# A change to a kernel

A Trainium2 kernel in raw Bass. Each change is traced through the code before it is run; then its result is given, and at the end why.

## The inputs

From the reference program:

~~~python
kernel_name = 'mk_decoder_postln_d1_seqx_r4_99ec3c'
~~~

The reference program's inputs, by name, type and shape:

~~~text
x: float32 [4, 1024, 256]
ctx_768: float32 [4, 64, 192]
mask_BxS2_bf1: bool [4, 64]
L0_attn_norm1_w: float32 [256]
L0_attn_norm2_w: float32 [256]
L0_attn_in_proj_w: float32 [1024, 256]
L0_attn_in_proj_b: float32 [1024]
L0_attn_conv_w: float32 [512, 1, 4]
L0_attn_conv_b: float32 [512]
L0_attn_x_proj_w: float32 [96, 512]
L0_attn_dt_proj_w: float32 [512, 64]
L0_attn_dt_proj_b: float32 [512]
L0_attn_A_log: float32 [512, 16]
L0_attn_D_ssm: float32 [512]
L0_attn_out_proj_w: float32 [256, 512]
L0_attn_out_proj_b: float32 [256]
L0_attn_proj_write_w: float32 [256, 256]
L0_attn_proj_read_w: float32 [256, 256]
L0_attn_decay: float32 []
L0_xattn_Wq: float32 [256, 256]
L0_xattn_Wk: float32 [192, 256]
L0_xattn_Wv: float32 [192, 256]
L0_xattn_Wo: float32 [256, 256]
L0_ffn_Wg: float32 [256, 8]
L0_ffn_bg: float32 [8]
L0_ffn_W1: float32 [8, 256, 1024]
L0_ffn_b1: float32 [8, 1024]
L0_ffn_W2: float32 [8, 1024, 256]
L0_ffn_b2: float32 [8, 256]
L0_ffn_gamma: float32 [256]
L0_ffn_beta: float32 [256]
~~~

## The kernel

This version passes the check below. Parts that the changes do not touch are left out, as marked.

~~~python
from contextlib import ExitStack
import numpy as np
import concourse.bass as bass
from concourse import mybir
ALU = mybir.AluOpType
ACT = mybir.ActivationFunctionType
AX = mybir.AxisListType
F32 = mybir.dt.float32
BF16 = mybir.dt.bfloat16
I32 = mybir.dt.int32
U32 = mybir.dt.uint32
U8 = mybir.dt.uint8
P = 128
# ... lines 14 to 19 left out
RING = 4
BANK = 512
# ... lines 22 to 27 left out
def decoder_layer(nc, x, ctxT, ctx_mask, norm1_w, norm2_w, in_wT, in_b, conv_w, conv_b, xp_wT, dt_wT, dt_b,
                  A_log, D_ssm, out_wT, out_b, write_wT, read_wT, decay, Wq, Wk, Wv, Wo,
                  Wg, bg, W1, b1, W2, b2, gamma, beta, out):
    B, T, D = x.shape
# ... lines 32 to 35 left out
    CD, M = ctxT.shape[1], ctxT.shape[2]
    HEADS = 16
    HD = D // HEADS
    E = Wg.shape[1]
    HID = W1.shape[2]
    TT = T // P
    KD = D // P
    KI = DI // P
    HALF = T // 2
    JT = HALF // P
    JS = JT - 1
    KH = HID // P
    CH = B * T // BANK
    NT = B * T // P
# ... lines 50 to 62 stand in the diff
        return b * PER_A + (OFF_A[stage] + j)
    def job_d(b, stage, j):
        return b * PER_D + (SETUP_D + OFF_D[stage] + j)
    def bank_a(stage, j):
        return (OFF_A[stage] + j) % RING
    def bank_d(stage, j):
        return (OFF_D[stage] + j) % RING
    END_A, END_D = B * PER_A, SETUP_D + B * PER_D
    FEWEST = 2 * B * T // P
    TILES = FEWEST + 2 * E
    STEPS = B * T // P
    ROUNDER = 1.5 * 2.0 ** 23
    LEAD = 3
    with ExitStack() as ctx:
        def sb(name, shape, dt=F32):
            return ctx.enter_context(nc.sbuf_tensor(name, shape, dt))
        def sem(name):
            return ctx.enter_context(nc.semaphore(name))
        psA = ctx.enter_context(nc.psum_tensor("psA", [P, RING, BANK], F32))
        psD = ctx.enter_context(nc.psum_tensor("psD", [P, RING, BANK], F32))
        c_dram = nc.dram_tensor("c_dram", (2 * B * 2 * NS, T // 2), F32, kind="Internal").ap()
# ... lines 84 to 86 left out
        ident = sb("ident", [P, P])
# ... lines 88 to 92 left out
        write_w_sb = sb("write_w_sb", [P, KD, D])
        read_w_sb = sb("read_w_sb", [P, KD, D])
# ... lines 95 to 106 left out
        strip = sb("strip", [P, T])
        kT = sb("kT", [P, KD, B, M])
        vdup = sb("vdup", [P, B, D])
# ... lines 110 to 112 left out
        mask_u8 = sb("mask_u8", [1, B, M], U8)
        mask_row = sb("mask_row", [1, B, M], BF16)
        mask_ones = sb("mask_ones", [1, P], BF16)
        mean_sq = sb("mean_sq", [P, JT])
        inv_rms = sb("inv_rms", [P, 2, JT])
        rt = sb("rt", [P, TT])
        rs = sb("rs", [P, TT])
        stats = sb("stats", [P, TT, 6])
        aggr = sb("aggr", [P, TT, 2])
        bc = sb("bc", [P, 2, JT, 2 * NS])
# ... lines 123 to 134 left out
        def carve(n):
            at[0] += n
            assert at[0] <= WORDS, at
            return arena[:, at[0] - n:at[0]]
        def by_token(words):
            return words.rearrange("p (t d) -> p t d", d=D)
        def by_ring(words):
            return words.rearrange("p (r t) -> p r t", t=HALF)
        def by_half(words):
            return words.rearrange("p (u r t) -> p u r t", u=2, t=HALF)
        xin = carve(2 * TT * D).rearrange("p (u t d) -> p u t d", u=2, d=D)
        gate = by_ring(carve(KI * HALF))
        yT_flat = carve(JT * DI)
        yT = yT_flat.rearrange("p (t d) -> p t d", d=DI)
        zeros = yT_flat[:, 0:4 * D]
        xnT = by_half(carve(2 * KD * HALF))
        xm = by_ring(carve(KI * HALF))
        xd = carve(HALF)
        dt = by_half(carve(2 * KI * HALF))
        soft_e = by_ring(carve(KI * HALF))
        dtu = soft_e
        soft_ln_flat = carve(KI * HALF)
        soft_ln = by_ring(soft_ln_flat)
        unused = by_token(soft_ln_flat)
        series = by_ring(carve(2 * HALF))
        is_small = carve(KI * HALF // 4).bitcast(U8).rearrange("p (r t) -> p r t", r=KI)
        uT = carve(2 * JT * DI).rearrange("p (u j d) -> p u j d", u=2, j=JT)
        carve(14)
        c_rows = by_ring(carve(4 * HALF))
        carve(2)
        da_ring = by_ring(carve(6 * HALF))
        h_ring = by_ring(carve(8 * HALF))
        g_flat = carve(2 * JT * DI)
        g = g_flat.rearrange("p (u j d) -> p u j d", u=2, j=JT)
        y_flat = carve(2 * KI * P)
        y = y_flat.rearrange("p (u k t) -> p u k t", u=2, k=KI)
        xn = by_token(y_flat)
        o2_tile = by_token(carve(2 * D))
        at[0] = 2 * TT * D
        base = by_token(carve(TT * D))
        x2_out = by_token(carve(TT * D))
        oT = carve(KD * (T + 1)).rearrange("p (k t) -> p k t", k=KD)
# ... lines 177 to 183 stand in the diff
        att = carve(2 * D).rearrange("p (u d) -> p u d", u=2)
        kblk = carve(KD * 8 * M).rearrange("p (k h m) -> p k h m", k=KD, h=8)
        vblk = carve(HEADS * VW).rearrange("p (q r d) -> p q r d", r=2, d=VW)
        o2 = by_token(carve(TT * D))
        at[0] = 0
        x2 = carve(NT * D).rearrange("p (t d) -> p t d", d=D)
        ys = carve(TILES * D).rearrange("p (t d) -> p t d", d=D)
        ys_flat = ys.rearrange("p t d -> p (t d)")
        x2T = ys_flat[:, 0:NT * D].rearrange("p (k t) -> p k t", k=KD)
        picked = ys_flat[:, 0:2 * NT * D].rearrange("p (r t d) -> p r t d", r=2, d=D)
        w1_sb = carve(2 * KD * HID).rearrange("p (u k f) -> p u k f", u=2, k=KD)
        w2_sb = carve(2 * KH * D).rearrange("p (u k f) -> p u k f", u=2, k=KH)
        b1_sb = carve(2 * HID).rearrange("p (u f) -> p u f", u=2)
        b2_sb = carve(2 * D).rearrange("p (u f) -> p u f", u=2)
# ... lines 198 to 204 left out
        tile_in, stage = write_w_sb[:, 0, :], write_w_sb[:, 1, :]
        token_now = read_w_sb[:, 1, 0:1].bitcast(U32)
# ... lines 207 to 213 left out
        over = write_w_sb[:, 0, :].rearrange("p (e j) -> p e j", e=E)
        steps = write_w_sb[:, 1, :].rearrange("p (e j) -> p e j", e=E)
        steps_i = read_w_sb[:, 1, :].bitcast(I32).rearrange("p (e j) -> p e j", e=E)
# ... lines 217 to 219 left out
        count = read_w_sb[:, 0, 0:E]
        ends = read_w_sb[:, 0, E:2 * E]
        firsts = read_w_sb[:, 0, 2 * E:3 * E]
        bound = sb("bound", [P, E + 1], I32)
        slot = sb("slot", [P, 2, NT], U32)
        below = sb("below", [P, P])
        wg_sb = sb("wg_sb", [P, KD, E])
        bg_sb = sb("bg_sb", [P, E])
        expert_id = sb("expert_id", [P, E])
        expert_i = sb("expert_i", [P, E], I32)
        gamma_sb = sb("gamma_sb", [P, D])
        beta_sb = sb("beta_sb", [P, D])
        fstats = strip[:, 0:12 * TT].rearrange("p (u t c) -> p u t c", u=2, c=6)
        faggr = strip[:, 12 * TT:16 * TT].rearrange("p (u t c) -> p u t c", u=2, c=2)
        frt = strip[:, 16 * TT:20 * TT].rearrange("p (u r t) -> p u r t", u=2, r=2)
        acc = picked[:, 0]
# ... lines 236 to 241 stand in the diff
        o2_again = sem("o2_again")
        o2_stored = [sem("o2_stored0"), sem("o2_stored1")]
        halo_ready = sem("halo_ready")
        halo_kept = sem("halo_kept")
        tap_ready = sem("tap_ready")
        x_again = sem("x_again")
        bg_full = sem("bg_full")
        bg_by_act, bg_by_dve = sem("bg_by_act"), sem("bg_by_dve")
        opened = sem("opened")
        act_full, act_drained = sem("act_full"), sem("act_drained")
        dve_full, dve_drained = sem("dve_full"), sem("dve_drained")
        consts_step = sem("consts_step")
        consts_ready = sem("consts_ready")
# ... lines 255 to 290 left out
        ln_stats = sem("ln_stats")
# ... lines 292 to 316 left out
        picked_in = [sem(f"picked_in{q}") for q in range(B)]
# ... lines 318 to 329 left out
        GROUPS = B // 2
# ... lines 331 to 356 left out
        for g0 in range(GROUPS):
            for slot_at in range(-1, ITEMS + 1):
                for r in range(CHUNKS):
                    for name, times, shift, by, later in STAGES:
                        if r in times and 0 <= slot_at + shift < ITEMS:
# ... lines 362 to 365 left out
                            bg_at[name, g0 * ITEMS + slot_at + shift, times.index(r)] = (len(bg_jobs), len(drained_by[by]))
# ... lines 367 to 393 left out
        def score_job(t, n):
            return order_d.index(("score", t, n))
        def out_job(t):
            return order_d.index(("out", t, 0))
        def probs_job(t, n):
            return order_a.index(("probs", t, n))
        def heads_job(t):
            return order_a.index(("heads", t, 0))
# ... lines 402 to 406 left out
        turn_order = [(k, 2 * q + half) for q in batch_order for half in range(2) for k in range(KD)]
        assert CH == 2 * B and x2_out.offset == x2[:, NT - TT:NT, :].offset
        block = ctx.enter_context(nc.Block())
        loads = [
# ... lines 411 to 414 left out
            (write_w_sb[:, :, :], write_wT.rearrange("(k p) f -> p k f", p=P)),
            (read_w_sb[:, :, :], read_wT.rearrange("(k p) f -> p k f", p=P)),
# ... lines 417 to 435 left out
        ] + [(ctx_sb[:, :, b, r * M:(r + 1) * M], ctxT[b].rearrange("(c p) m -> p c m", p=CP))
             for b in range(B) for r in range(2)]
# ... lines 438 to 449 left out
        def _(sp):
# ... lines 451 to 465 left out
            def keep_o2(i, j):
                u, q, m, h = item_at(i % ITEMS)
                sp.wait_ge(bg_by_dve, taken("mo", i, j))
                sp.dma_start(o2_dram[u, h * JT + j], o2_tile[:, j % 2, :]).then_inc(o2_stored[j % 2], 16)
            for g0 in range(GROUPS):
                i0 = g0 * ITEMS
                store_c(i0)
                for v in range(ITEMS * NS):
# ... lines 474 to 479 left out
                    if n < JT - 1 and q - 2 >= 4:
# ... lines 481 to 485 left out
                    sp.dma_start(c_rows[:, v % C_SLOTS, :], c_dram[i * NS + n:i * NS + n + 1, :].broadcast_to([P, HALF]))\
                      .then_inc(c_loaded[v % C_SLOTS], 16)
                for j in range(1, JT):
                    keep_o2(i0 + ITEMS - 2, j)
                for j in range(JT):
                    keep_o2(i0 + ITEMS - 1, j)
                for u in range(2):
# ... lines 493 to 496 left out
                    else:
                        sp.wait_ge(act_drained, job_a(b - 1, "oT", 2 * KD) + RING)
# ... lines 499 to 506 left out
                    if b + 2 < B:
# ... lines 508 to 514 left out
            sp.wait_ge(x2_stored, 16 * B)
            sp.wait_ge(ln_done, B * 2 * TT)
            sp.dma_start(x2[:, 2 * TT:3 * TT, :], x2_dram[2 * TT:3 * TT].rearrange("t p d -> p t d")).then_inc(x2_middle, 16)
            keep_x2(B - 1)
# ... lines 519 to 521 left out
            tiles = sp.value_load(bound[0:1, E:E + 1], min_val=FEWEST, max_val=TILES)
            with sp.Fori(0, tiles + 1) as i:
# ... lines 524 to 529 left out
            for q in range(B):
                sp.wait_ge(fin_step, FIN_PER * (q + 1))
                sp.dma_start(out_v[:, q * TT:(q + 1) * TT, :], acc[:, q * TT:(q + 1) * TT, :]).then_inc(stored, 16)
            sp.wait_ge(stored, 16 * B)
        @block.gpsimd
        def _(pool):
            pool.memset(zeros[:, :], 0.0).then_inc(consts_ready, 1)
            pool.memset(ident[:, :], 0.0).then_inc(consts_step, 1)
# ... lines 538 to 541 left out
            pool.iota(iota_i, pattern=[[1, T]], base=-1, channel_multiplier=-1).then_inc(consts_ready, 1)
# ... lines 543 to 546 left out
            pool.affine_select(out=ident[:, :], in_=ident[:, :], compare_op=ALU.not_equal, fill=1.0, base=0,
# ... lines 548 to 558 left out
            pool.affine_select(out=strip[:, :], in_=strip[:, :], compare_op=ALU.is_ge, fill=0.0, base=-1,
                               pattern=[[1, T]], channel_multiplier=-1).then_inc(consts_ready, 1)
            for g0 in range(GROUPS):
                i0 = g0 * ITEMS
                def add_bias(i):
                    u, q, m, h = item_at(i - i0)
                    rows = xin[:, u, h * JT:(h + 1) * JT, :]
                    pool.tensor_tensor(rows, rows, out_b_sb[:, :].unsqueeze(1).broadcast_to([P, JT, D]), ALU.add)\
                        .then_inc(xb_ready, 1)
                def normalise(i):
# ... lines 569 to 573 left out
                    if i - 3 >= i0:
                        pool.wait_ge(bg_full, filled("mo", i - 3, JT - 1))
                    pool.wait_ge(inverse, 2 * (i + 1))
                    for j in range(JT):
                        pool.tensor_scalar(xn[:, j, :], xin[:, u, h * JT + j, :],
# ... lines 579 to 595 left out
                def weigh_c(c):
                    q, n, f = chunk(c)
                    v = c // KI
                    if f == 0:
                        pool.wait_ge(c_loaded[v % C_SLOTS], 16 * (g0 * ITEMS * NS // C_SLOTS + v // C_SLOTS + 1))
                        u, layer_half, m, h = item_at(q)
                        if h == 0:
                            pool.wait_ge(scanned, g0 * RUN + c + KI)
                            first = c % H_SLOTS
                            pool.tensor_copy(carry[:, u, n, :].unsqueeze(2),
                                             h_ring[:, first:first + KI, HALF - 1:HALF]).then_inc(carried, 1)
                            pool.wait_ge(carried, (g0 * 4 + m * 2 + u) * NS + n + 1)
                    pool.wait_ge(scanned, g0 * RUN + c + 1)
                    pool.tensor_tensor(h_ring[:, c % H_SLOTS, :], h_ring[:, c % H_SLOTS, :],
                                       c_rows[:, v % C_SLOTS, :], ALU.mult).then_inc(c_weighed, 1)
                pool.wait_ge(w_loaded, LOADED)
                for c in range(-2 * CHUNKS, RUN + TAIL):
# ... lines 613 to 621 left out
                    if p is not None and r in CUBIC:
                        soften(i0 + p, CUBIC.index(r))
                for u in range(2):
                    b = g0 * 2 + u
                    pool.wait_ge(x_again, b * 16 + 16)
                    if u == 0:
                        pool.wait_ge(bg_by_dve, taken("mo", i0 + ITEMS - 1, JT - 1))
# ... lines 629 to 635 left out
            pool.wait_ge(ln_done, B * 2 * TT)
# ... lines 637 to 641 left out
            pool.wait_ge(x2_stored, 16 * (B + 1))
            pool.wait_ge(dve_drained, END_D + 7 + RING)
# ... lines 644 to 669 left out
            for e in range(E - 2, E):
                tiles = keep_results(e)
            pool.wait_ge(y_stored, tiles * 16)
# ... lines 673 to 678 left out
        def _(act):
            for dst, src in loads[1::2]:
                act.dma_start(dst, src).then_inc(w_loaded, 16)
            act.sem_inc(act_drained, RING)
# ... lines 683 to 692 left out
            def drain(job, bank, dst, width=BANK, func=ACT.Copy, **kw):
                act.wait_ge(act_full, job + 1)
                act.activation(dst, psA[:, bank, 0:width], func, **kw).then_inc(act_drained, 1)
            def turned(b, stage, dst, scale=None, shift=0, halves_first=True):
                for j in range(2 * KD):
                    k, half = (j % KD, j // KD) if halves_first else (j // 2, j % 2)
                    kw = {} if scale is None else {"scale": scale[:, k:k + 1]}
                    drain(job_a(b, stage, j), bank_a(stage, j),
                          dst[:, k, shift + half * HALF:shift + (half + 1) * HALF], **kw)
            def root_of(dst, src, scale, ready, eps=0):
                act.wait_ge(*ready)
                act.activation(dst, src, ACT.Sqrt, scale=scale, bias=eps_sb[:, eps:eps + 1]).then_inc(root, 1)
            for g0 in range(GROUPS):
# ... lines 706 to 709 left out
                def square(i, j):
# ... lines 711 to 716 left out
                    act.activation(unused[:, j, :], xin[:, u, h * JT + j, :], ACT.Square, accum_out=mean_sq[:, j:j + 1])\
                       .then_inc(squares, 1)
                def log_rms(i):
                    act.wait_ge(squares, JT * (i + 1))
                    act.activation(inv_rms[:, 0, :], mean_sq[:, :], ACT.Ln, scale=1.0 / D, bias=eps_sb[:, 0:1]).then_inc(inverse, 1)
                def find_rms(i):
                    if i > 0:
                        act.wait_ge(normed, JT * i)
                    act.wait_ge(inverse, 2 * i + 1)
                    act.activation(inv_rms[:, 1, :], inv_rms[:, 0, :], ACT.Exp, scale=-0.5).then_inc(inverse, 1)
                def keep_y(i, f):
# ... lines 728 to 730 left out
                    act.activation(yT[:, :, f * P:(f + 1) * P], psA[:, f, :].rearrange("p (t c) -> p t c", t=JT), ACT.Copy)\
# ... lines 732 to 786 left out
                for c in range(-2 * CHUNKS, RUN + TAIL):
# ... lines 788 to 793 left out
                    if k is not None and r in KEEP_Y:
                        keep_y(i0 + k, KEEP_Y.index(r))
                    if p2 is not None and r in SQUARE:
                        square(i0 + p2, SQUARE.index(r))
                    if p is not None and r - 1 in XNT:
                        j = XNT.index(r - 1)
# ... lines 800 to 802 left out
                    if p is not None and r - 1 in IN:
                        last_tap(i0 + p, IN.index(r - 1))
                    if s is not None and r - 1 in GATE:
                        f = GATE.index(r - 1)
                        if f == 0 and s >= 1:
                            act.wait_ge(bg_by_dve, taken("turn", i0 + s - 1, JT - 1))
# ... lines 809 to 817 left out
                    if p is not None and r - 1 in BCT:
                        i = i0 + p
                        act.wait_ge(bg_full, filled("bcT", i, 0))
                        act.activation(bc[:, p % 2, :, :], psD[:, bg_bank("bcT", i, 0), 0:JT * 2 * NS]
                                       .rearrange("p (t c) -> p t c", t=JT), ACT.Copy).then_inc(bg_by_act, 1)
                    if p is not None and r - 1 in Z:
                        decline(i0 + p, Z.index(r - 1))
# ... lines 825 to 828 left out
                    if r == LOGS:
                        if p is not None:
                            logarithms(i0 + p)
                        if p2 is not None:
                            log_rms(i0 + p2)
                    if p2 is not None and r == RMS:
                        find_rms(i0 + p2)
                    if p is not None and r - 1 in UT:
                        i, f = i0 + p, UT.index(r - 1)
                        act.wait_ge(bg_full, filled("uT", i, f))
                        act.activation(uT[:, p % 2, :, f * P:(f + 1) * P], psD[:, bg_bank("uT", i, f), :]
                                       .rearrange("p (t c) -> p t c", t=JT), ACT.Copy).then_inc(bg_by_act, 1)
                for u in range(2):
                    b = g0 * 2 + u
# ... lines 843 to 850 stand in the diff
                        for n in range(2):
                            act.wait_ge(dve_drained, job_d(b, "score", score_job(t, n)) + 1 + RING)
                            act.activation(prob[:, t % 4, n, :], prob[:, t % 4, n, :], ACT.Exp).then_inc(expo, 1)
                    exps(0)
                    exps(1)
                    for t in range(TT + 2):
                        if t < TT:
                            for n in range(2):
                                j = probs_job(t, n)
                                drain(job_a(b, "probs", j), bank_a("probs", j), probT[:, t % 4, n, :])
                        if t + 2 < TT:
                            exps(t + 2)
                        if t >= 2:
                            j = heads_job(t - 2)
                            act.wait_ge(act_full, job_a(b, "probs", j) + 1)
                            act.activation(attT[:, :, (t - 2) * P:(t - 1) * P], psA[:, bank_a("probs", j), 0:KD * P]
                                           .rearrange("p (k t) -> p k t", k=KD), ACT.Copy).then_inc(act_drained, 1)
                    root_of(rt[:, :], aggr[:, :, 1], 1.0, (ln_stats, b * (4 * TT) + 4 * TT))
            for j, (k, c) in enumerate(turn_order):
                drain(END_A + j, j % RING, x2T[:, k, c * BANK:(c + 1) * BANK])
# ... lines 871 to 873 left out
            def tile_turned(i):
                act.wait_ge(tileT_full, i + 2)
                act.activation(tileT, psA[:, 0, 0:KD * P].rearrange("p (k t) -> p k t", k=KD), ACT.Copy)\
# ... lines 877 to 894 left out
            for q in range(B):
# ... lines 896 to 900 left out
        def _(pe):
            def claim_a(job):
                pe.wait_ge(act_drained, job + 1)
            def claim_d(job):
                pe.wait_ge(dve_drained, job + 1)
            def turn(b, stage, src, ready=None, first=0):
                for j in range(2 * KD):
                    k, half = j % KD, j // KD
                    if ready is not None and k == 0:
                        pe.wait_ge(ready, first + (half + 1) * JT)
                    claim_a(job_a(b, stage, j))
                    for t in range(JT):
                        mm = pe.transpose(psA[:, bank_a(stage, j), t * P:(t + 1) * P],
                                          src[:, half * JT + t, k * P:(k + 1) * P], ident[:, :])
                    mm.then_inc(act_full, 1)
            def product(out_ap, pairs):
                for i, (lhs, rhs) in enumerate(pairs):
                    mm = pe.matmul(out_ap, lhs, rhs, start=i == 0, stop=i == len(pairs) - 1)
                return mm
            def token_rows(bank, ps, t0, lhs, rhs, tiles):
                for r in range(2):
                    mm = product(ps[:, bank, r * D:(r + 1) * D],
                                 [(lhs[:, k, (t0 + r) * P:(t0 + r + 1) * P], rhs[:, k, :]) for k in range(tiles)])
                return mm
            pe.wait_ge(w_loaded, LOADED)
            pe.wait_ge(consts_ready, CONSTS)
            for m in range(KD):
                claim_d(m)
                product(psD[:, m, 0:B * M].rearrange("p (b m) -> p b m", b=B),
                        [(wk_sb[:, c, m * P:(m + 1) * P], ctx_sb[:, c, :, 0:M]) for c in range(2)])\
                    .then_inc(dve_full, 1)
            for j in range(B // 2):
                claim_d(KD + j)
                for r in range(2):
# ... lines 935 to 940 stand in the diff
                    q = bg_at[name, i, j][0]
                    if q >= 2:
                        by, count, time = bg_jobs[q - 2]
                        pe.wait_ge(bg_by_act if by == "act" else bg_by_dve, count)
                def turn_y(i, j):
                    pe.wait_ge(y_kept, (i + 1) * KI)
                    claim_bg("turn", i, j)
                    for f in range(KI):
                        mm = pe.transpose(psD[:, bg_bank("turn", i, j), f * P:(f + 1) * P], yT[:, j, f * P:(f + 1) * P], ident[:, :])
                    mm.then_inc(bg_full, 1)
                def leave(i, j):
                    claim_bg("mo", i, j)
                    pe.wait_ge(bg_by_dve, taken("turn", i, j))
                    product(psD[:, bg_bank("mo", i, j), 0:D], [(y[:, j % 2, f, :], out_w_sb[:, f, :]) for f in range(KI)])\
                        .then_inc(bg_full, 1)
                def turn_xn(i, k):
                    pe.wait_ge(normed, (i + 1) * JT)
                    claim_bg("xnT", i, k)
                    for t in range(JT):
                        mm = pe.transpose(psD[:, bg_bank("xnT", i, k), t * P:(t + 1) * P], xn[:, t, k * P:(k + 1) * P], ident[:, :])
                    mm.then_inc(bg_full, 1)
                def project_in(name, i, f, column):
                    pe.wait_ge(bg_by_act, taken("xnT", i, KD - 1))
                    claim_bg(name, i, f)
                    product(psD[:, bg_bank(name, i, f), :],
                            [(in_w_sb[:, k, column * P:(column + 1) * P], xnT[:, i % 2, k, :]) for k in range(KD)])\
                        .then_inc(bg_full, 1)
                def project_x(i, half):
                    if half == 0:
                        claim_bg("xd", i, 0)
                    for k in range(2 * half, 2 * half + 2):
# ... lines 972 to 974 left out
                    if half == 1:
                        mm.then_inc(bg_full, 1)
                def turn_bc(i):
                    claim_bg("bcT", i, 0)
                    pe.wait_ge(bg_by_act, taken("xd", i, 0))
                    for t in range(JT):
                        mm = pe.transpose(psD[:, bg_bank("bcT", i, 0), t * 2 * NS:(t + 1) * 2 * NS],
                                          xd[R:R + 2 * NS, t * P:(t + 1) * P], ident[R:R + 2 * NS, R:R + 2 * NS])
# ... lines 983 to 987 left out
                def turn_u(i, f):
                    pe.wait_ge(dtu_ready, i * KI + f + 1)
                    claim_bg("uT", i, f)
                    for t in range(JT):
                        mm = pe.transpose(psD[:, bg_bank("uT", i, f), t * P:(t + 1) * P], dtu[:, f, t * P:(t + 1) * P], ident[:, :])
                    mm.then_inc(bg_full, 1)
                def fill(c):
# ... lines 995 to 999 left out
                    for j in range(JT):
                        mm = pe.transpose(psD[:, c % FILL_BANKS, j * P:(j + 1) * P],
                                          g[:, (c // KI) % 2, j, c % KI * P:(c % KI + 1) * P], ident[:, :])
                    mm.then_inc(dbu_full, 1)
                def open_y(i, f):
                    if i > i0:
                        pe.wait_ge(y_kept, (i - 1) * KI + f + 1)
                    for j in range(JT):
                        mm = pe.matmul(psA[:, f, j * P:(j + 1) * P], xm[:, f, j * P:(j + 1) * P], diag_d[:, f, :],
                                       start=j == 0, stop=False, skip_group_check=True)
                    mm.then_inc(opened, 1)
                def add_y(c):
# ... lines 1012 to 1015 left out
                    for j in range(JT):
                        mm = pe.matmul(psA[:, f, j * P:(j + 1) * P], h_ring[:, c % H_SLOTS, j * P:(j + 1) * P], ident[:, :],
                                       is_transpose=True, start=False, stop=n == NS - 1, skip_group_check=True)
                    mm.then_inc(summed, 1)
                claim_a(job_a(2 * g0, "oT", 0) + RING - 1)
                claim_d(job_d(2 * g0, "mem", 0) + RING - 1)
                if g0 == 0:
                    pe.wait_ge(diag_ready, KI)
                for c in range(-2 * CHUNKS, RUN + TAIL):
# ... lines 1025 to 1029 left out
                    if k is not None and r in TURN:
                        turn_y(i0 + k, TURN.index(r))
                    if k is not None and r in MO:
                        leave(i0 + k, MO.index(r))
                    if p is not None and r in XNT:
                        turn_xn(i0 + p, XNT.index(r))
                    if p is not None and r in IN:
                        project_in("in", i0 + p, IN.index(r), IN.index(r))
                    if p is not None and r in XD_HALVES:
                        project_x(i0 + p, XD_HALVES.index(r))
                    if p is not None and r in BCT:
                        turn_bc(i0 + p)
                    if p is not None and r in Z:
                        project_dt(i0 + p, Z.index(r))
                    if p is not None and r in UT:
                        turn_u(i0 + p, UT.index(r))
                    if s is not None and r in GATE:
                        project_in("gate", i0 + s, GATE.index(r), KI + GATE.index(r))
                pe.wait_ge(bg_by_dve, taken("mo", i0 + ITEMS - 1, JT - 1))
                for u in range(2):
                    b = g0 * 2 + u
                    pe.wait_ge(o2_again, b * 16 + 16)
                    turn(b, "oT", o2)
                    pe.wait_ge(act_drained, job_a(b, "oT", 2 * KD) + RING)
                    pe.wait_ge(blocks_ready, b * 3 + 1)
                    for j in range(TT // 2):
                        claim_a(job_a(b, "v", j))
                        token_rows(bank_a("v", j), psA, 2 * j, oT[:, :, 1:T + 1], write_w_sb, KD).then_inc(act_full, 1)
                    for j, (i, half) in enumerate(MEM_S):
                        lo, hi = max(P * i, half * HALF), (half + 1) * HALF
                        claim_d(job_d(b, "mem", j))
# ... lines 1061 to 1081 stand in the diff
                        if f == 0:
                            pe.wait_ge(act_drained, job_a(b, "xaT", (half + 1) * KD) + RING)
                        claim_a(job_a(b, "qT", j))
                        product(psA[:, bank_a("qT", j), :], [(wq_sb[:, k, f * P:(f + 1) * P],
                                xaT[:, k, half * HALF:(half + 1) * HALF]) for k in range(KD)]).then_inc(act_full, 1)
                    pe.wait_ge(act_drained, job_a(b, "qT", 2 * KD) + RING)
                    pe.wait_ge(blocks_ready, b * 3 + 3)
                    def scores(t):
                        for n in range(2):
                            j = score_job(t, n)
                            claim_d(job_d(b, "score", j))
                            bank = psD[:, bank_d("score", j), :]
                            pe.matmul(bank, qT[:, n, t * P:(t + 1) * P], kblk[:, n, :, :].rearrange("p h m -> p (h m)"),
                                      start=True, stop=False)
                            pe.matmul(bank.rearrange("p (h m) -> p h m", h=8), mask_ones[:, :], mask_row[0:1, bass.ds(b, 1), :].broadcast_to([1, 8, M]),
                                      start=False, stop=True).then_inc(dve_full, 1)
                    def turn_probs(t):
                        for n in range(2):
                            j = probs_job(t, n)
                            pe.wait_ge(expo, b * (2 * TT) + (2 * t + n + 1))
                            claim_a(job_a(b, "probs", j))
                            for q in range(4):
                                mm = pe.transpose(psA[:, bank_a("probs", j), q * P:(q + 1) * P],
                                                  prob[:, t % 4, n, q * P:(q + 1) * P], ident[:, :])
                            mm.then_inc(act_full, 1)
                    def weigh(t):
                        j = out_job(t)
                        claim_d(job_d(b, "score", j))
                        pe.wait_ge(act_drained, job_a(b, "probs", probs_job(t, 1)) + 1 + RING)
                        for q in range(HEADS // 2):
                            mm = pe.matmul(psD[:, bank_d("score", j), q * 2 * VW:(q + 1) * 2 * VW],
                                           probT[:, t % 4, q // 4, (q % 4) * P:(q % 4 + 1) * P],
                                           vblk[:, q, :, :].rearrange("p h d -> p (h d)"), start=True, stop=True)
                        mm.then_inc(dve_full, 1)
                    def turn_heads(t):
                        j = heads_job(t)
                        pe.wait_ge(dve_drained, job_d(b, "score", out_job(t)) + 1 + RING)
                        claim_a(job_a(b, "probs", j))
                        for k in range(KD):
                            mm = pe.transpose(psA[:, bank_a("probs", j), k * P:(k + 1) * P],
                                              att[:, t % 2, k * P:(k + 1) * P], ident[:, :])
                        mm.then_inc(act_full, 1)
# ... lines 1124 to 1134 left out
                    pe.wait_ge(act_drained, job_a(b, "probs", 3 * TT) + RING)
                    for j in range(TT // 2):
                        claim_d(job_d(b, "wo", j))
                        token_rows(bank_d("wo", j), psD, 2 * j, attT, wo_sb, KD).then_inc(dve_full, 1)
            def turn_x2(q):
                for j, (k, c) in enumerate(turn_order):
                    if c // 2 == q:
                        claim_a(END_A + j)
                        for t in range(4):
                            mm = pe.transpose(psA[:, j % RING, t * P:(t + 1) * P],
                                              x2[:, 4 * c + t, k * P:(k + 1) * P], ident[:, :])
                        mm.then_inc(act_full, 1)
            def logits(q):
                j = batch_order.index(q)
                claim_d(END_D + j)
                pe.wait_ge(act_drained, END_A + 2 * KD * (j + 1) + RING)
                for t in range(TT):
                    mm = product(psD[:, (END_D + j) % RING, t * E:(t + 1) * E],
                                 [(x2T[:, k, (TT * q + t) * P:(TT * q + t + 1) * P], wg_sb[:, k, :])
                                  for k in range(KD)])
                mm.then_inc(dve_full, 1)
            pe.wait_ge(ln_done, B * 2 * TT)
# ... lines 1157 to 1163 left out
            logits(batch_order[B - 1])
            pe.wait_ge(route_step, SEL_STEP)
            for j, lhs in enumerate((below, ones)):
                claim_d(END_D + 4 + j)
                pe.matmul(psD[:, (END_D + 4 + j) % RING, 0:NT * E], lhs[:, :], sel.rearrange("p t e -> p (t e)"),
                          start=True, stop=True).then_inc(dve_full, 1)
            claim_d(END_D + 6)
            for n in range(2 * NT):
                if n % 16 == 0:
                    pe.wait_ge(one_hot, (n // 16 + 1) * 17)
                mm = pe.matmul(psD[:, (END_D + 6) % RING, 0:TILES + LEAD], one_lo[:, n, :], one_hi[:, n, :],
                               start=n == 0, stop=n == 2 * NT - 1)
            mm.then_inc(dve_full, 1)
            def turn_tile(i):
                pe.wait_ge(xs_loaded, i * 16 + 16)
                pe.wait_ge(tileT_ready, i + 1)
                for k in range(KD):
                    mm = pe.transpose(psA[:, 0, k * P:(k + 1) * P],
                                      tile_in[:, k * P:(k + 1) * P], ident[:, :])
                mm.then_inc(tileT_full, 1)
            def first_product(i, r, n, d=0):
# ... lines 1185 to 1187 left out
                product(psD[:, n, :], [(tileT[:, k, :], w1_sb[:, r, k, n * BANK:(n + 1) * BANK])
                                       for k in range(KD)]).then_inc(hid_full, 1)
            def turn_hidden(i, d=0):
                for n in range(2):
                    pe.wait_ge(gelu_ready, i * 2 + (2 * d + n + 3))
                    pe.wait_ge(hidT_ready, i * 2 + (2 * d + n + 3))
                    for k in range(4):
                        mm = pe.transpose(psA[:, 1 + n, k * P:(k + 1) * P],
                                          act_hid[:, (4 * n + k) * P:(4 * n + k + 1) * P], ident[:, :])
# ... lines 1197 to 1207 left out
            pe.wait_ge(dve_drained, END_D + 7 + RING)
            pe.wait_ge(act_drained, END_A + KD * CH + RING)
# ... lines 1210 to 1227 left out
        def _(dve):
            dve.sem_inc(dve_drained, RING)
# ... lines 1230 to 1256 left out
            for f in range(KI):
                dve.tensor_scalar(diag_d[:, f, :], ident[:, :], d_sb[:, f:f + 1], None, ALU.mult).then_inc(diag_ready, 1)
# ... lines 1259 to 1262 left out
            dve.tensor_tensor(tap_sum[:, 0, :], tap_sum[:, (TAPS - 1) % 2, :], in_b_sb[:, 0:KI], ALU.mult).then_inc(tap_ready, 1)
            dve.wait_ge(tap_ready, 4)
            dve.tensor_tensor(tap_bias[:, :], tap_sum[:, 0, :], conv_b_sb[:, :], ALU.add).then_inc(tap_ready, 1)
            dve.tensor_scalar(halo[:, 0, :, :], in_b_sb[:, 0:KI].unsqueeze(2).broadcast_to([P, KI, TAPS - 1]), -1.0, None, ALU.mult)\
               .then_inc(tap_ready, 1)
            dve.wait_ge(tap_ready, 6)
            sum_halo(halo[:, 0, :, :], halo_sum[:, 0, :, :], 4)
            dve.wait_ge(expert_ready, 1)
            dve.wait_ge(consts_ready, CONSTS)
            for m in range(KD):
                dve.wait_ge(dve_full, m + 1)
                dve.tensor_copy(kT[:, m, :, :].rearrange("p b m -> p (b m)"), psD[:, m, 0:B * M]).then_inc(dve_drained, 1)
            for j in range(B // 2):
# ... lines 1276 to 1281 stand in the diff
                    dve.bn_stats(stats[:, t, :], z[:, t, :]).then_inc(ln_stats, 1)
            def layer_norm(b, n, z, dst):
                dve.wait_ge(ln_stats, b * (4 * TT) + (2 * TT * n + TT))
                alone(dve)
                for t in range(TT):
                    dve.bn_aggr(aggr[:, t, :], stats[:, t, :]).then_inc(ln_stats, 1)
                dve.wait_ge(root, b * 2 + (1 + n))
                dve.reciprocal(rs[:, :], rt[:, :]).then_inc(inv_std, 1)
                dve.wait_ge(inv_std, b * 3 + (1 + 2 * n))
                if n == 0:
                    dve.scalar_tensor_tensor(rs[:, :], aggr[:, :, 1], VAR_LIMIT / D, rs[:, :],
                                             op0=ALU.is_le, op1=ALU.mult).then_inc(inv_std, 1)
                    dve.wait_ge(inv_std, b * 3 + 2)
                if n == 1:
                    dve.wait_ge(x2_stored, b * 16 + 16)
                for t in range(TT):
                    dve.tensor_scalar(dst[:, t, :], z[:, t, :], aggr[:, t, 0:1], rs[:, t:t + 1],
                                      ALU.subtract, ALU.mult).then_inc(ln_done, 1)
            for g0 in range(GROUPS):
# ... lines 1301 to 1310 left out
                def leave(i, j):
                    bank = bg_wait("mo", i, j)
                    u, q, m, h = item_at(i - i0)
                    t = h * JT + j
# ... lines 1315 to 1323 left out
                def convolve(i, f, tap):
# ... lines 1325 to 1333 left out
                    last = dve.scalar_tensor_tensor(xm[:, f, cols:], bank[:, 0:HALF - cols], conv_w_sb[:, f, tap:tap + 1],
                                                    xm[:, f, cols:], op0=ALU.mult, op1=ALU.add)
                    last.then_inc(conv_step, 1)
                    if cols == TAPS - 1:
# ... lines 1338 to 1344 left out
                        dve.tensor_copy(halo[:, 1 + u, f, :], bank[:, HALF - cols:HALF]).then_inc(bg_by_dve, 1)
# ... lines 1346 to 1369 left out
                def scan(c):
# ... lines 1371 to 1378 left out
                    dve.tensor_tensor_scan(h_ring[:, c % H_SLOTS, :], da_ring[:, c % DA_SLOTS, :], psD[:, c % FILL_BANKS, :],
                                           0.0 if h == 0 else carry[:, u, n, f:f + 1], ALU.mult, ALU.add)\
                       .then_inc(scanned, 1)
                for c in range(-2 * CHUNKS, RUN + TAIL):
# ... lines 1383 to 1389 left out
                    if k is not None and r - 2 in MO:
                        leave(i0 + k, MO.index(r - 2))
                    if p is not None:
# ... lines 1393 to 1396 left out
                        if r - 2 in Z:
                            add_dt_b(i0 + p, Z.index(r - 2))
                    if k is not None and r - 1 in TURN:
                        gate_y(i0 + k, TURN.index(r - 1))
# ... lines 1401 to 1412 left out
                for u in range(2):
                    b = g0 * 2 + u
                    dve.memset(oT[:, :, 0:1], 0.0).then_inc(blocks_ready, 1)
                    for j, (i, half) in enumerate(MEM_S):
                        lo, hi = max(P * i, half * HALF), (half + 1) * HALF
                        at0 = sm_first[(i, half)]
                        dve.wait_ge(dve_full, job_d(b, "mem", j) + 1)
                        dve.tensor_tensor(sm_flat[:, at0:at0 + hi - lo], psD[:, bank_d("mem", j), 0:hi - lo],
                                          strip[:, lo - P * i:hi - P * i], ALU.mult).then_inc(dve_drained, 1)
# ... lines 1422 to 1432 left out
                    for j in range(TT // 2):
                        dve.wait_ge(dve_full, job_d(b, "rp", j) + 1)
                        dve.scalar_tensor_tensor(base[:, 2 * j:2 * j + 2, :].rearrange("p t d -> p (t d)"),
                                                 psD[:, bank_d("rp", j), :], ALPHA * SHRINK,
                                                 base[:, 2 * j:2 * j + 2, :].rearrange("p t d -> p (t d)"),
                                                 op0=ALU.mult, op1=ALU.add).then_inc(dve_drained, 1)
                        if j >= 1:
                            tile_stats(b, "rp", j - 1, base)
                    tile_stats(b, "rp", TT // 2 - 1, base)
                    layer_norm(b, 0, base, xa)
                    def less_max(t):
                        for n in range(2):
                            j = score_job(t, n)
                            bank = psD[:, bank_d("score", j), :].rearrange("p (h m) -> p h m", h=8)
                            dve.wait_ge(dve_full, job_d(b, "score", j) + 1)
                            dve.tensor_reduce(mx[:, n, :], bank, AX.X, ALU.max).then_inc(score_max, 1)
                            dve.wait_ge(score_max, b * (2 * TT) + (2 * t + n + 1))
                            if t >= 4:
                                dve.wait_ge(act_full, job_a(b, "probs", probs_job(t - 4, n)) + 1)
                            dve.tensor_tensor(prob[:, t % 4, n, :].rearrange("p (h m) -> p h m", h=8), bank,
                                              mx[:, n, :].unsqueeze(2).broadcast_to([P, 8, M]), ALU.subtract)\
                               .then_inc(dve_drained, 1)
                    def normalise(t):
                        bank = psD[:, bank_d("score", out_job(t)), 0:HEADS * VW].rearrange("p (h d) -> p h d", h=HEADS)
                        dve.wait_ge(dve_full, job_d(b, "score", out_job(t)) + 1)
                        dve.reciprocal(rsum[:, t % 2, :], bank[:, :, HD]).then_inc(sum_inv, 1)
                        dve.wait_ge(sum_inv, b * TT + (t + 1))
                        if t >= 2:
                            dve.wait_ge(act_full, job_a(b, "probs", heads_job(t - 2)) + 1)
                        dve.tensor_tensor(att[:, t % 2, :].rearrange("p (h d) -> p h d", h=HEADS), bank[:, :, 0:HD],
                                          rsum[:, t % 2, :].unsqueeze(2).broadcast_to([P, HEADS, HD]), ALU.mult)\
                           .then_inc(dve_drained, 1)
# ... lines 1465 to 1471 left out
                    for j in range(TT // 2):
                        dve.wait_ge(dve_full, job_d(b, "wo", j) + 1)
                        dve.tensor_tensor(base[:, 2 * j:2 * j + 2, :].rearrange("p t d -> p (t d)"),
                                          psD[:, bank_d("wo", j), :],
                                          xa[:, 2 * j:2 * j + 2, :].rearrange("p t d -> p (t d)"), ALU.add)\
                           .then_inc(dve_drained, 1)
# ... lines 1478 to 1481 left out
            for j, q in enumerate(batch_order):
                dve.wait_ge(dve_full, END_D + j + 1)
                dve.tensor_tensor(logit[:, TT * q:TT * (q + 1), :], psD[:, (END_D + j) % RING, 0:8 * E]
                                  .rearrange("p (t e) -> p t e", e=E),
                                  bg_sb[:, :].unsqueeze(1).broadcast_to([P, 8, E]), ALU.add).then_inc(dve_drained, 1)
            dve.wait_ge(dve_drained, END_D + 4 + RING)
# ... lines 1488 to 1514 left out
            for j, dst in enumerate((place, total)):
                dve.wait_ge(dve_full, END_D + 5 + j)
                dve.tensor_copy(dst.rearrange("p t e -> p (t e)"), psD[:, (END_D + 4 + j) % RING, 0:NT * E])\
                   .then_inc(dve_drained, 1)
            dve.wait_ge(dve_drained, END_D + 6 + RING)
# ... lines 1520 to 1550 left out
            dve.wait_ge(dve_full, END_D + 7)
            dve.tensor_copy(token_of, psD[:, (END_D + 6) % RING, 0:TILES + LEAD]).then_inc(dve_drained, 1)
# ... lines 1553 to 1557 left out
            def copy_turned(i, d=0):
                for n in range(2):
                    dve.wait_ge(turn_full, i * 2 + (2 * d + n + 3))
                    dve.tensor_copy(hidT[:, 4 * n:4 * n + 4, :].rearrange("p k t -> p (k t)"), psA[:, 1 + n, :])\
# ... lines 1562 to 1602 left out
            for q in range(B):
# ... lines 1604 to 1619 left out
def _layouts(np, a):
    def vec(v):
        return v.reshape(-1, 128).T
    def rows(v):
        return v.reshape(v.shape[0] // 128, 128, -1).transpose(1, 0, 2)
    return {
        "x": a["x"], "ctxT": a["ctx_768"].transpose(0, 2, 1), "ctx_mask": a["mask_BxS2_bf1"].view(np.uint8),
        "norm1_w": vec(a["L0_attn_norm1_w"]), "norm2_w": vec(a["L0_attn_norm2_w"]),
        "in_wT": a["L0_attn_in_proj_w"].T, "in_b": vec(a["L0_attn_in_proj_b"]),
        "conv_w": rows(a["L0_attn_conv_w"][:, 0, :]), "conv_b": vec(a["L0_attn_conv_b"]),
        "xp_wT": a["L0_attn_x_proj_w"].T, "dt_wT": a["L0_attn_dt_proj_w"].T, "dt_b": vec(a["L0_attn_dt_proj_b"]),
        "A_log": rows(a["L0_attn_A_log"]), "D_ssm": vec(a["L0_attn_D_ssm"]),
        "out_wT": a["L0_attn_out_proj_w"].T, "out_b": a["L0_attn_out_proj_b"],
        "write_wT": a["L0_attn_proj_write_w"].T, "read_wT": a["L0_attn_proj_read_w"].T,
# ... lines 1634 to 1655 left out
~~~

## The check

Each version is built for the chip and then run in the instruction-level simulator with its race detector on. The run must end, and the outputs must be finite and agree with the reference within bounds. A version can fail by a data race, a semaphore race, a deadlock, NaN or inf, wrong values, a read of memory that it has not written, or a refusal by the build. The simulator fills memory that was never written with NaN and refuses most reads of bytes that still belong to an earlier tile.

## Change 1, to the kernel above

~~~diff
--- before.py
+++ after.py
@@ -50,13 +50,13 @@
     CP = CD // 2
     VW = HD + 1
     assert HALF == BANK and M * 8 == BANK and KI * P == BANK
-    SEQ_A = [("oT", 2 * KD), ("v", TT // 2), ("rT", 2 * KD),
+    SEQ_A = [("oT", 2 * KD), ("v", TT // 2),
              ("xaT", 2 * KD), ("qT", 2 * KD), ("probs", 3 * TT)]
-    MEM_S = [(i, h) for i in range(TT) for h in range(2) if (h + 1) * JT > i]
+    MEM_S = [(i, h) for h in range(2) for i in range((h + 1) * JT)]
     SEQ_D = [("mem", len(MEM_S)), ("rp", TT // 2), ("score", 3 * TT), ("wo", TT // 2)]
     OFF_A, PER_A = offsets(SEQ_A)
     OFF_D, PER_D = offsets(SEQ_D)
-    SETUP_D = 4
+    SETUP_D = 8
     assert PER_A % RING == 0 and PER_D % RING == 0 and all(v % RING == 0 for v in
            (OFF_A["oT"], OFF_D["mem"]))
     def job_a(b, stage, j):
@@ -177,7 +177,7 @@
         v_sb = by_token(carve(TT * D))
         sm_first, sm_words = offsets([((i, hh), (hh + 1) * BANK - max(P * i, hh * BANK)) for i, hh in MEM_S])
         sm_flat = carve(sm_words)
-        rT, xaT, qT, attT = (carve(KD * T).rearrange("p (k t) -> p k t", k=KD) for _ in range(4))
+        xaT, qT, attT = (carve(KD * T).rearrange("p (k t) -> p k t", k=KD) for _ in range(3))
         xa = by_token(carve(TT * D))
         prob = carve(8 * BANK).rearrange("p (u n c) -> p u n c", u=4, n=2)
         probT = carve(8 * BANK).rearrange("p (u n c) -> p u n c", u=4, n=2)
@@ -236,6 +236,7 @@
         iota_i = base[:, 0:T // D, :].rearrange("p t d -> p (t d)").bitcast(I32)
         ctx_sb = g_flat[0:CP, 0:2 * B * 2 * M].rearrange("p (c b m) -> p c b m", c=2, b=B)
         wk_sb = g_flat[0:CP, 1024:1024 + 2 * D].rearrange("p (c d) -> p c d", c=2)
+        write_T = h_ring[:, 0, :].rearrange("p (k f) -> p k f", k=KD)
         wv_sb = g_flat[0:CP, 2048:2048 + 2 * D].rearrange("p (c d) -> p c d", c=2)
         w_loaded = sem("w_loaded")
         x_loaded = [sem("x_loaded0"), sem("x_loaded1")]
@@ -843,8 +844,7 @@
                     turned(b, "oT", oT, shift=1)
                     for j in range(TT // 2):
                         drain(job_a(b, "v", j), bank_a("v", j), v_sb[:, 2 * j:2 * j + 2, :].rearrange("p t d -> p (t d)"))
-                    turned(b, "rT", rT, halves_first=False)
-                    root_of(rt[:, :], aggr[:, :, 1], 1.0, (ln_stats, b * (4 * TT) + 2 * TT), 1)
+                        root_of(rt[:, :], aggr[:, :, 1], 1.0, (ln_stats, b * (4 * TT) + 2 * TT), 1)
                     turned(b, "xaT", xaT)
                     turned(b, "qT", qT, halves_first=False)
                     def exps(t):
@@ -935,6 +935,16 @@
                     mm = product(psD[:, KD + j, r * D:(r + 1) * D],
                                  [(ctx_sb[:, c, 2 * j + r, :], wv_sb[:, c, :]) for c in range(2)])
                 mm.then_inc(dve_full, 1)
+            for m in range(KD):
+                claim_d(KD + B // 2 + m)
+                for k in range(KD):
+                    mm = pe.transpose(psD[:, m, k * P:(k + 1) * P], write_w_sb[:, k, m * P:(m + 1) * P], ident[:, :])
+                mm.then_inc(dve_full, 1)
+            pe.wait_ge(dve_drained, 2 * KD + B // 2 + RING)
+            for m in range(KD):
+                claim_d(2 * KD + B // 2 + m)
+                product(psD[:, KD + m, 0:D], [(write_T[:, k, m * P:(m + 1) * P], read_w_sb[:, k, :]) for k in range(KD)])\
+                    .then_inc(dve_full, 1)
             for g0 in range(GROUPS):
                 i0 = g0 * ITEMS
                 def claim_bg(name, i, j):
@@ -1061,21 +1071,15 @@
                         product(psD[:, bank_d("mem", j), 0:hi - lo],
                                 [(oT[:, k, P * i:P * i + P], oT[:, k, 1 + lo:1 + hi]) for k in range(KD)]).then_inc(dve_full, 1)
                     pe.wait_ge(act_drained, job_a(b, "v", TT // 2) + RING)
-                    pe.wait_ge(dve_drained, job_d(b, "mem", len(MEM_S)) + RING)
-                    for j in range(2 * KD):
-                        k, half = j // 2, j % 2
-                        claim_a(job_a(b, "rT", j))
-                        tiles = [i for i in range(TT) if (i, half) in MEM_S]
-                        for i in tiles:
-                            lo, hi = max(P * i, half * HALF), (half + 1) * HALF
-                            at0 = sm_first[(i, half)]
-                            mm = pe.matmul(psA[:, bank_a("rT", j), lo - half * HALF:HALF], v_sb[:, i, k * P:(k + 1) * P],
-                                           sm_flat[:, at0:at0 + hi - lo], start=i == 0, stop=i == tiles[-1])
-                        mm.then_inc(act_full, 1)
-                    pe.wait_ge(act_drained, job_a(b, "rT", 2 * KD) + RING)
                     for j in range(TT // 2):
                         claim_d(job_d(b, "rp", j))
-                        token_rows(bank_d("rp", j), psD, 2 * j, rT, read_w_sb, KD).then_inc(dve_full, 1)
+                        for t in (2 * j, 2 * j + 1):
+                            half = t // JT
+                            pe.wait_ge(dve_drained, job_d(b, "mem", MEM_S.index((t, half))) + 1 + RING)
+                            at0 = [sm_first[(i, half)] + P * t - max(P * i, half * HALF) for i in range(t + 1)]
+                            mm = product(psD[:, bank_d("rp", j), t % 2 * D:(t % 2 + 1) * D],
+                                         [(sm_flat[:, at0[i]:at0[i] + P], v_sb[:, i, :]) for i in range(t + 1)])
+                        mm.then_inc(dve_full, 1)
                     turn(b, "xaT", xa, ln_done, b * (2 * TT))
                     for j in range(2 * KD):
                         f, half = j // 2, j % 2
@@ -1276,6 +1280,12 @@
                 dve.wait_ge(dve_full, KD + j + 1)
                 dve.tensor_copy(vdup[:, 2 * j:2 * j + 2, :].rearrange("p b d -> p (b d)"), psD[:, KD + j, :])\
                    .then_inc(dve_drained, 1)
+            for m in range(KD):
+                dve.wait_ge(dve_full, KD + B // 2 + m + 1)
+                dve.tensor_copy(write_T[:, m, :], psD[:, m, 0:D]).then_inc(dve_drained, 1)
+            for m in range(KD):
+                dve.wait_ge(dve_full, 2 * KD + B // 2 + m + 1)
+                dve.tensor_copy(write_w_sb[:, m, :], psD[:, KD + m, 0:D]).then_inc(dve_drained, 1)
             def tile_stats(b, stage, j, z):
                 dve.wait_ge(dve_drained, job_d(b, stage, j) + 1 + RING)
                 for t in (2 * j, 2 * j + 1):
~~~

### Trace

1. The hunks in diff order.
   - Layout constants: `SEQ_A` loses "rT", `MEM_S` is ordered by half first, and `SETUP_D` goes from 4 to 8.
   - Arena: `rT` is no longer carved, so `xaT`, `qT`, `attT` and everything carved after them up to `o2` start KD*T words lower.
   - New view `write_T` on `h_ring[:, 0, :]`.
   - ScalarE tail: the `rT` turn is removed, and `root_of(...)` on `rt`/`aggr`/`ln_stats`/`root` now stands at another indentation.
   - TensorE setup: KD transposes and KD products into psD banks m and KD+m.
   - TensorE tail: the wait for all "mem" drains, the rT matmuls and the rT drain wait are gone. "rp" multiplies `sm_flat` with `v_sb`.
   - VectorE setup: copies into `write_T` and back into `write_w_sb`.

2. Sizes. The assert gives HALF = BANK = 512, so T = 1024, TT = 8 and JT = 4. `psD[:, bank, r * D:(r + 1) * D]` with r in 0..1 fills a bank, and `drain` of v takes two tiles of D in 512 columns, so D = 256 and KD = 2. The old `SETUP_D = 4` equals KD + B//2, so B = 4. New setup jobs: 2 + 2 + 2 + 2 = 8, which matches. `PER_A` = 4+4+4+4+24 = 40 and `PER_D` = 12+4+24+4 = 44, both multiples of 4. "oT" and "mem" have offset 0. The asserts hold.

3. Are the setup banks ordered? RING is first added to `dve_drained`, giving 4. The transposes are jobs 4 and 5: `claim_d(4)` waits for 5, which is job 0 drained, the last user of bank 0; `claim_d(5)` waits for 6 and bank 1. The products are jobs 6 and 7 in banks 2 and 3: `claim_d(6)` waits for 7, job 2 drained; `claim_d(7)` waits for 8. The reads of `write_T` follow `pe.wait_ge(dve_drained, 2 * KD + B // 2 + RING)` = 10, which means six jobs drained, both `write_T` copies included. VectorE waits for `dve_full` 5, 6, 7, 8, one per job. These close.

4. Is `write_w_sb` overwritten under a reader? VectorE writes it after `dve_full` reaches 7. The transposes that read it raised `dve_full` to 5 and 6, and the Trainium skill says matmuls complete in program order. The product reads `write_T` and `read_w_sb`, not `write_w_sb`. Its later reader is "v", behind `claim_d(job_d(2 * g0, "mem", 0) + RING - 1)`: for g0 = 0 that is job 8+3 = 11, a wait for 12 = 8 drains + 4. Closed.

5. Do the values fit? `write_T[p, m, k*P+q]` holds `write_w_sb[q, k, m*P+p]`. The product contracts over the column index of the write weight and gives (write^T · read^T) rows m*P.., stored at `write_w_sb[:, m, :]`. "v" then yields o·(W·R), so applying the causal mask product afterwards gives the read result directly. The width 2*256 equals the one slot of `h_ring`. Operands are SBUF in and PSUM out for TensorE, PSUM in and SBUF out for VectorE, all F32. Legal.

6. Do the "rp" slices fit? t = 0: half 0, `MEM_S.index((0, 0))` = 0, at0 = sm_first[(0,0)] + 0. t = 3: index 3, i = 0..3, offsets 384, 256, 128, 0 within tiles that start at P*i. t = 4: half 1, index 4+4 = 8; i = 0..3 start at 512, so the offset is 0, and i = 4 also has 0. t = 7: index 11; i = 4 gives 896-512 = 384 and i = 7 gives 0. Each slice is 128 wide and inside its block. The wait for drain index+1 covers every (i, half) with i ≤ t, since the new order puts them earlier. The removed full "mem" wait is replaced by these, and the last one is for all 12. Each group in a bank half starts after the former is complete, so cleared written-bits break nothing. Closed.

7. Does removing the rT drain wait leave `v_sb` uncovered? The printed context keeps `pe.wait_ge(act_drained, job_a(b, "v", TT // 2) + RING)` before "rp". For b = 0 it waits for 4 + 4 + 4 = 12: four oT drains and all four v drains. So "rp" needs every v drain. What does ScalarE do between those drains?

8. ScalarE after the change:
   `for j in range(TT // 2):`
   `    drain(job_a(b, "v", j), ...)`
   `    root_of(rt[:, :], aggr[:, :, 1], 1.0, (ln_stats, b * (4 * TT) + 2 * TT), 1)`
   The call has 24 leading spaces, the same as `drain`, so it is in the loop body and runs four times per batch. Before, it ran once, after the rT turn.

9. By hand for b = 0. The four oT drains take `act_drained` from 4 to 8. At j = 0 the v drain makes it 9. Then `root_of` begins with `act.wait_ge(*ready)`, which is `ln_stats` ≥ 16. ScalarE issues nothing further until that is met.

10. Who raises `ln_stats` to 16? The printed incrementers are `bn_stats` in `tile_stats` (8 for the "rp" stage) and `bn_aggr` in `layer_norm` (8). `tile_stats(b, "rp", j, base)` waits for `dve_drained` at `job_d(b, "rp", j) + 1 + RING`, and that drain waits for `dve_full` at `job_d(b, "rp", j) + 1`. That increment comes from the "rp" product on TensorE, which stands behind the wait of step 7 for `act_drained` ≥ 12. The value is 9, and the next increments (v drains j = 1, 2, 3) stand behind ScalarE's wait.

11. Could another instruction fill either count? `act_drained` is raised in the tail by `drain` and the heads copy, all later on the same ScalarE queue. The old sum 4*TT per batch for `ln_stats` is exactly 8+8+8+8 from the two norms, so no other source fits the passing thresholds. The cycle is closed: ScalarE waits for VectorE's statistics, VectorE for "rp", TensorE for ScalarE's drains.

12. Remaining places. Were the cycle absent, `root` would be raised four times by the first norm while `dve.wait_ge(root, b * 2 + (1 + n))` counts one, a secondary miscount that is never reached. The arena shift lowers `o2` and its neighbours by 2048 words; the lines that order the reload of `o2` against the main loop's last reads are partly left out, so that place stays open. `h_ring` slot 0 in setup is next written by VectorE's scans, after `dve_full` 8 shows the products finished.

13. Weighing. The algebra, the setup job counts and the slices hold. The indented `root_of` makes a three-engine cycle in batch 0, independent of timing. A race through the shifted arena is only possible, and no line shows it. The forecast is that the run stops in the first batch's tail with TensorE at `act_drained` ≥ 12, ScalarE at `ln_stats` ≥ 16 and VectorE at the first "rp" `dve_full` wait.

Verdict before the run: it deadlocks (chance of passing: 2 in 100).

### Result

The version deadlocked.

~~~text
DeadlockException: Deadlock detected!
simulate(): machine quiescent with 30 timeline(s) still parked — deadlock:
  core 0 I-17766: parked on SemWait { wait: SyncWait { sync_type: semaphore, id: 115, ant_name: Some("act_drained"), wait_mode: sem_ge_imm, wait_value: Some(12), wait_reg: None }, receive_overhead_ns: 12 }
  core 0 I-2574: parked on SemWait { wait: SyncWait { sync_type: semaphore, id: 109, ant_name: Some("x_again"), wait_mode: sem_ge_imm, wait_value: Some(32), wait_reg: None }, receive_overhead_ns: 35 }
  core 0 I-29862: parked on SemWait { wait: SyncWait { sync_type: semaphore, id: 116, ant_name: Some("dve_full"), wait_mode: sem_ge_imm, wait_value: Some(21), wait_reg: None }, receive_overhead_ns: 7 }
[cut]
~~~

## Trying a fix

Steps 8 to 11 found this fault: `root_of` sits in the v loop. The message's `act_drained` 12 is TensorE's wait before "rp", and `dve_full` 21 is VectorE's first "rp" wait, 8 + 12 + 1. ScalarE's `ln_stats` wait is not in the shown part.

~~~diff
--- before.py
+++ after.py
@@ -845,5 +845,5 @@
                     for j in range(TT // 2):
                         drain(job_a(b, "v", j), bank_a("v", j), v_sb[:, 2 * j:2 * j + 2, :].rearrange("p t d -> p (t d)"))
-                        root_of(rt[:, :], aggr[:, :, 1], 1.0, (ln_stats, b * (4 * TT) + 2 * TT), 1)
+                    root_of(rt[:, :], aggr[:, :, 1], 1.0, (ln_stats, b * (4 * TT) + 2 * TT), 1)
                     turned(b, "xaT", xaT)
                     turned(b, "qT", qT, halves_first=False)
~~~

All four v drains now come before the `ln_stats` wait, so `act_drained` reaches 12, "rp" runs and the statistics follow. `root` rises once per norm, as `b * 2 + (1 + n)` counts. The combined weights, slices and setup counts hold by hand. The remaining risk is the arena, where `o2` and its neighbours moved down 2048 words under waits that are partly left out. That risk is small beside the closed fault. Chance of passing: 88 in 100.

The patched version passed the check.

The run confirms that with the call after the loop the kernel ends with outputs within bounds; it was not run on a chip. The patch cures the fault: it takes one call out of the v loop and gives up no part of the change. The arena shift, the setup products and the "rp" slices passed together with it, and no run tested any of them alone. No other printed place shows the same slip.

## Why change 1 failed

The rule comes from the code: a wait may not stand before an increment on its own queue when the increments it awaits depend on that increment. Before the change, `root_of` stood after the v loop and after the rT turn, so every drain that TensorE needed for "rp" was already issued ahead of it.

A chip would hang too (not run), since its engines run in-order streams tied by semaphores; the Trainium skill's page on debugging hangs lists unsatisfiable waits as a cause.

The trace in hindsight. The forecast of the trace was right, and steps 8 to 11 decided it. ScalarE's `ln_stats` wait stays inferred from the code.

Step 12's extra `root` increments were never reached, and the patched version calls `root_of` once per norm. Its doubt about the shifted arena rested on left-out lines. The patched version keeps that shift and passed, which settles the doubt for the simulator only.

To carry over. When an edit moves a waiting call or removes the code around it, check which increments of its own queue now stand behind the call. Here the indentation decides that. Then count that semaphore at the call's first run against the waits that the other engines must pass before they can satisfy the call.
